# A change to a kernel

A Trainium2 kernel in raw Bass. Each change is traced through the code before it is run; then its result is given, and at the end why.

## The inputs

From the reference program:

~~~python
kernel_name = 'mk_decoder_postln_d1_seqx_r8_881c36'
~~~

The reference program's inputs, by name, type and shape:

~~~text
x: float32 [64, 128, 128]
ctx_768: float32 [64, 120, 96]
mask_BxS2_bf1: bool [64, 120]
L0_attn_Wq: float32 [128, 128]
L0_attn_Wk: float32 [128, 128]
L0_attn_Wv: float32 [128, 128]
L0_xattn_g_norm: float32 [128]
L0_xattn_null_kv: float32 [2, 64]
L0_xattn_Wq: float32 [128, 1024]
L0_xattn_Wkv: float32 [96, 2048]
L0_xattn_Wout: float32 [1024, 128]
L0_xattn_g_out: float32 [128]
L0_ffn_Wg: float32 [8, 128]
L0_ffn_W1: float32 [8, 128, 512]
L0_ffn_W2: float32 [8, 256, 128]
~~~

## The kernel

This version passes the check below. Parts that the changes do not touch are left out, as marked.

~~~python
from contextlib import ExitStack
import concourse.bass as bass
from concourse import mybir
F32 = mybir.dt.float32
F32R = mybir.dt.float32r
BF16 = mybir.dt.bfloat16
I32 = mybir.dt.int32
U8 = mybir.dt.uint8
ALU = mybir.AluOpType
ACT = mybir.ActivationFunctionType
AX_X = mybir.AxisListType.X
B, T, D = 64, 128, 128
S2, C = 120, 96
H, E = 16, 64
KEYS = S2 + 1
GB = 4
NG = B // GB
HH = H // 2
HB = HH // 2
HP = H // 2
X, K2, FI = 8, 2, 256
TOKENS = B * T
CAP = int(TOKENS * K2 * 1.25 / X)
SLOTS = X * CAP
# ... lines 25 to 27 left out
SKIP = 2 * SLOTS
EPS = 1e-5
BANK = 512
DW = D + 3
FILL_ROWS = 1024
# ... lines 33 to 44 left out
    def link(self, ins):
        ins.then_inc(self.sem, 1)
        self.n += 1
        if self.loop is None:
            self.eng.wait_ge(self.sem, self.n)
        else:
            i, start, per, _ = self.loop
            self.eng.wait_ge(self.sem, i * per + (self.n - start * per))
def wait(eng, sem, value):
    if not isinstance(value, int) or value > 0:
        eng.wait_ge(sem, value)
def decoder(nc, x, xT_in, ctxT_in, mask, wqT_s, wkT_s, wv_s, g_norm, null_kv, wq_c, wkv, wout, g_out, wgT_in, w1, w2, out):
    with ExitStack() as stack:
        def sb(name, shape, dt=F32):
            return stack.enter_context(nc.sbuf_tensor(name, shape, dt))
# ... lines 60 to 66 left out
        ps_s, ps_t, ps_v, ps_w = pair("ps_scores"), pair("ps_turned"), pair("ps_values"), pair("ps_work")
        W, F = 0, 1
        ident = sb("ident", [128, 128])
        causal = sb("causal", [T, T])
        before = sb("before", [128, 128], BF16)
        ones_b = sb("ones_b", [128, 128], BF16)
        rev = sb("rev", [128, X])
        neg_half = sb("neg_half", [128, GB])
        zeros = sb("zeros", [128, FILL_ROWS // 128, D])
        unused = sb("unused", [128, FILL_ROWS // 128, DW])
# ... lines 77 to 83 left out
        wk_hi, wk_lo = sb("wk_hi", [C, H * E], F32R), sb("wk_lo", [C, H * E], F32R)
        wv_hi, wv_lo = sb("wv_hi", [C, H * E], F32R), sb("wv_lo", [C, H * E], F32R)
        wout_sb = sb("wout_sb", [128, H * E // 128, D])
        g_col = sb("g_col", [D, 1])
        g_out_bc = sb("g_out_bc", [T, D])
# ... lines 89 to 112 left out
        V = [sb(f"V{i}", [KEYS, H, E]) for i in range(2)]
        top = sb("top", [T, 2, HB])
        shifted = [sb(f"shifted{i}", [T, 2, HB, KEYS]) for i in range(2)]
        P = [sb(f"P{i}", [T, H, KEYS]) for i in range(2)]
        PT = sb("PT", [KEYS, HH, T])
# ... lines 118 to 125 stand in the diff
        x2T = sb("x2T", [D, GB, T])
        logits = sb("logits", [T, GB, X])
        m12 = sb("m12", [T, 2, GB])
        eq, L2 = sb("eq", [T, GB, X]), sb("L2", [T, GB, X])
# ... lines 130 to 149 stand in the diff
                       out_rstd x1_rstd x1_norm x2_rstd x1_saved x1T_split ctxT_split rows_laid
                       dve_chain pool_chain act_chain waited""".split():
            s[name] = sem(name)
        with ExitStack() as early:
# ... lines 154 to 156 left out
            wq_f, wk_f, wv_f = eb("wq_f", [D, H * E]), eb("wk_f", [C, H * E]), eb("wv_f", [C, H * E])
# ... lines 158 to 162 left out
        def part_of(flat, at, *shape):
            return flat[:, at:at + shape[0] * shape[1]].rearrange("p (r n) -> p r n", n=shape[1])
# ... lines 165 to 172 left out
        routed_last = flat_k[:, 4 * SG:4 * SG + K2 * GB * DW].rearrange("p (j b n) -> p j b n", j=K2, b=GB)
# ... lines 174 to 176 left out
        r3 = [r1, r2, x1, x_raw]
# ... lines 178 to 198 left out
        every, early_three, last_one = slice(0, GB), slice(0, GB - 1), slice(GB - 1, GB)
        def all_groups(eng, group, chain=None, links=0):
# ... lines 201 to 209 left out
        def alone(eng):
            eng.sem_inc(s["waited"], 1)
# ... lines 212 to 216 left out
        def _(sp):
# ... lines 218 to 222 left out
            sp.dma_start(wk_f[:], wkv[:, 0:H * E]).then_inc(s["wk_in"], 16)
# ... lines 224 to 226 left out
            for half in range(2):
                sp.dma_start(mask_u8[B * half:B * (half + 1), :], mask).then_inc(s["mask_in"], 16)
                sp.dma_start(null_k[E * half:E * (half + 1), :], null_kv[0].rearrange("(e o) -> e o", o=1)).then_inc(s["mask_in"], 16)
            sp.dma_start(wv_f[:], wkv[:, H * E:2 * H * E]).then_inc(s["wv_in"], 16)
            for i in range(2):
                sp.dma_start(V[i][S2:KEYS], null_kv[1:2, :].unsqueeze(1).broadcast_to([1, H, E])).then_inc(s["small_in"], 16)
            sp.dma_start(wgT[:], wgT_in).then_inc(s["small_in"], 16)
            sp.dma_start(g_out_bc[:], g_out.rearrange("(o d) -> o d", o=1).broadcast_to([T, D])).then_inc(s["small_in"], 16)
            sp.dma_start(wout_sb[:], wout.rearrange("(j p) d -> p j d", p=128)).then_inc(s["wout_in"], 16)
            def preset_slots():
                sp.wait_ge(s["unused_set"], 1)
                for z in range(0, SLOTS, FILL_ROWS):
                    sp.dma_start(xs_d[z:z + FILL_ROWS].rearrange("(p r) d -> p (r d)", p=128),
                                 unused[:].rearrange("p r d -> p (r d)")).then_inc(s["xs_filled"], 16)
# ... lines 241 to 328 left out
        def _(pool):
# ... lines 330 to 334 left out
            def split_ctx(g):
                pool.wait_ge(s["ctx_in"], g * 16 + 16)
                alone(pool)
                pool.tensor_copy(ctxT_hi[:], ctxT[:]).then_inc(s["ctx_hi_set"], 1)
                pool.wait_ge(s["ctx_hi_set"], g + 1)
                alone(pool)
                pool.tensor_tensor(ctxT_lo[:], ctxT[:], ctxT_hi[:].bitcast(F32), ALU.subtract).then_inc(s["ctxT_split"], 1)
            def select(g):
                alone(pool)
                of = ident_b[:, g * GB:(g + 1) * GB] if isinstance(g, int) else ident_b[:, bass.ds(g * GB, GB)]
                pool.tensor_copy(sel[:], of.unsqueeze(2).broadcast_to([128, GB, T])).then_inc(s["sel_set"], 1)
            chain.link(pool.memset(causal[:], 0.0))
            pool.affine_select(out=causal[:], in_=causal[:], pattern=[[-1, T]], compare_op=ALU.is_ge,
# ... lines 348 to 350 left out
            chain.link(pool.memset(ident_b[:], 0.0))
            for half in range(2):
# ... lines 353 to 360 stand in the diff
                chain.link(pool.memset(t[:], 1.0))
            chain.link(pool.affine_select(out=before[:], in_=before[:], pattern=[[1, 128]], compare_op=ALU.is_gt,
                                          fill=0.0, base=0, channel_multiplier=-1))
            for e in range(X):
# ... lines 365 to 374 stand in the diff
                rsqrt(rs1[:], mv1[:, :, 1], lnt[:, 0, :]).then_inc(s["x1_rstd"], 1)
            def self_scale(g):
                var = mv1[:, :, 1]
                pool.wait_ge(s["x1_rstd"], g + 1)
                chain.link(pool.tensor_tensor(lnt[:, 1, :], rs1[:], rs1[:], ALU.mult))
                chain.link(pool.tensor_tensor(lnt[:, 2, :], lnt[:, 1, :], var, ALU.mult))
                rsqrt(rn1[:, 1, :], lnt[:, 2, :], lnt[:, 0, :]).then_inc(s["x1_norm"], 1)
# ... lines 382 to 386 left out
            alone(pool)
            pool.tensor_tensor(wv_lo[:], wv_f[:], wv_hi[:].bitcast(F32), ALU.subtract).then_inc(s["wv_split"], 1)
            def norm_probs(m, par, half):
                pool.wait_ge(s["totals_done"], m)
                alone(pool)
                part = P[par][:, HH * half:HH * (half + 1), :]
                pool.tensor_tensor(part, part, rec[half][:].unsqueeze(2).broadcast_to([T, HH, KEYS]),
                                   ALU.mult).then_inc(s["probs_normed"], 1)
            def scatter(b, rows=routed):
                for j in range(2):
                    pool.indirect_dma_start(
                        out=xs_d, out_offset=bass.IndirectOffsetOnAxis(ap=(slot if rows is routed else slot_last)[:, j, b:b + 1], axis=0),
                        in_=rows[:, j, b, :], in_offset=None, bounds_check=SLOTS - 1,
                        oob_is_err=False).then_inc(s["scattered"], 16)
            def group(g):
                for k in range(GB):
# ... lines 403 to 406 left out
                    if k == 3 and more(g):
                        self_rstd(g + 1)
                        pool.wait_ge(s["v_done"], GB * g + GB)
# ... lines 410 to 416 stand in the diff
                        scatter(k)
# ... lines 418 to 421 left out
                    if k == 0 and places(g):
                        pool.wait_ge(s["slots_done"], g - 1)
                        pool.wait_ge(s["rows_laid"], g - 1)
                        pool.wait_ge(s["xs_filled"], 16 * SLOTS // FILL_ROWS)
                        alone(pool)
                        scatter(0)
                    if k == 1 and routes(g):
                        pool.wait_ge(s["r2_var"], g)
                        rsqrt(rs2[:], mv2[:, :, 1], lne2[:]).then_inc(s["x2_rstd"], 1)
                    if 1 <= k <= 2 and places(g):
                        scatter(k)
                    if k == 2 and (not isinstance(g, int) or g < NG):
                        if routes(g):
                            pool.wait_ge(s["r2_done"], GB * g)
                        alone(pool)
                        pool.tensor_copy(x1_late[:], x1[:, 1:GB, :]).then_inc(s["x1_saved"], 1)
                    if k == 3 and routes(g) and more(g):
# ... lines 439 to 441 left out
                        alone(pool)
                        pool.tensor_copy(routed[:, :, :, 0:D], x2[:].unsqueeze(1).broadcast_to([T, 2, GB, D])).then_inc(s["rows_laid"], 1)
# ... lines 444 to 450 stand in the diff
            for j in range(K2):
                chain.link(pool.memset(routed_last[:, j, :, D + 2], float(1 - j)))
            pool.wait_ge(s["slots_done"], NG - 1)
            pool.wait_ge(s["rows_laid"], NG - 1)
# ... lines 455 to 461 stand in the diff
            scatter(2)
            scatter(3)
            pool.wait_ge(s["slots_done"], NG)
# ... lines 465 to 467 left out
            pool.wait_ge(s["slots_done"], NG + 1)
# ... lines 469 to 472 left out
            def expert_pair(i):
                for u in range(2 * GPX):
                    t = 2 * GPX * i + u
                    pool.wait_ge(s["y_kept"], t + 1)
                    alone(pool)
                    for r in range(4):
                        pool.indirect_dma_start(
                            out=ys_d, out_offset=bass.IndirectOffsetOnAxis(ap=xg[u % RING][:, r, D:D + 1].bitcast(I32), axis=0),
                            in_=yg[u % 2][:, r, :], in_offset=None, bounds_check=TOKENS * K2 - 1,
# ... lines 482 to 485 left out
            def token_groups(i):
                for u in range(TRING):
# ... lines 488 to 491 left out
                    rsqrt(rs3[u][:], mv3[u][:, :, 1], lne3[u % 2]).then_inc(s["r3_rstd"], 1)
# ... lines 493 to 498 left out
        def _(act):
            def copy(dst, src, **kw):
                return nc.scalar.activation(dst, src, ACT.Copy, **kw)
            def self_AV(g):
                act.wait_ge(s["sA_done"], g + 1)
                copy(sA[:].rearrange("p b t -> p (b t)"), ps_w[:, F, :]).then_inc(s["sA_kept"], 1)
                act.wait_ge(s["sV_done"], g + 1)
                copy(sV[:].rearrange("p b t -> p (b t)"), ps_w[:, W, :]).then_inc(s["sV_kept"], 1)
            def self_exp(g):
                act.wait_ge(s["sS_masked"], g + 1)
                for b in range(GB):
                    last = nc.scalar.activation(sP[:, b, :], sS[:, b, :], ACT.Exp, bias=s_nmax[:, b:b + 1],
                                                accum_out=s_sum[:, b:b + 1])
                last.then_inc(s["sP_done"], 1)
            def self_PT(g):
                act.wait_ge(s["sPT_done"], g + 1)
                copy(sPT[:].rearrange("p b t -> p (b t)"), ps_w[:, F, :]).then_inc(s["sPT_kept"], 1)
            def turn_x1(g):
                act.wait_ge(s["x1T_done"], g + 1)
                copy(x1T_hi[:].rearrange("p b t -> p (b t)"), ps_w[:, F, :]).then_inc(s["x1T_kept"], 1)
            def keep_kq(g, parts, bank=bank):
                for i in parts:
                    act.wait_ge(s["a_done"], g * H + (i + 1))
# ... lines 522 to 536 left out
            def exp_half(cnt, k, half):
                act.wait_ge(s["shifted_done"], cnt + (half + 1))
# ... lines 539 to 542 left out
                act.wait_ge(s["PT_done"], cnt + (half - 1))
                copy(PT[:].rearrange("p h t -> p (h t)"), ps_t[:KEYS].rearrange("p b n -> p (b n)")).then_inc(s["PT_kept"], 1)
# ... lines 545 to 550 stand in the diff
                    cnt = 2 * GB * g + 2 * k
                    if k == 0 and c:
# ... lines 553 to 557 left out
                        if isinstance(g, int) and g == 0:
                            keep_kq(0, range(HP + HB, H), first_bank)
                    if k == 3 and routes(g):
                        act.wait_ge(s["logits_done"], g)
                        copy(logits[:].rearrange("p b e -> p (b e)"), ps_w[:, F, 0:GB * X]).then_inc(s["logits_kept"], 1)
                    if p:
                        keep_PT(cnt, 0)
                    if c:
                        ahead = isinstance(g, int) and g == 0 and k == 0
                        if ahead:
                            exp_half(cnt, k, 0)
                        act.wait_ge(s["v_done"], GB * g + (k + 1))
# ... lines 570 to 575 stand in the diff
                        self_exp(g + 1)
                    if p:
# ... lines 578 to 582 left out
                    if k == 2 and routes(g):
                        act.wait_ge(s["x2T_done"], g)
                        copy(x2T[:].rearrange("p b t -> p (b t)"), ps_w[:, W, :]).then_inc(s["x2T_kept"], 1)
# ... lines 586 to 596 left out
                    if k == 3 and more(g):
                        keep_kq(g + 1, range(7, H))
                    if k == 3 and routes(g) and more(g):
                        keep_ex(g)
            def keep_ex(g, of=every):
                act.wait_ge(s["dlt_done"], g)
                nc.scalar.activation(ex[:, of], dlt[:, of], ACT.Exp).then_inc(s["ex_done"], 1)
# ... lines 604 to 609 stand in the diff
            copy(routed[:, 0, :, 0:D], x2[:])
# ... lines 611 to 616 stand in the diff
                act.wait_ge(s["x2_done"], count)
                act.wait_ge(s["scores_done"], last_half)
                copy(routed_last[:, 0, of, 0:D], x2[:, of])
                act.wait_ge(s["x2T_done"], count)
                copy(x2T[:, of].rearrange("p b t -> p (b t)"), x2T_from[:, 0:n * T]).then_inc(s["x2T_kept"], 1)
                act.wait_ge(s["logits_done"], count)
                act.wait_ge(s["picked_done"], count - 1)
                copy(logits[:, of].rearrange("p b e -> p (b e)"), logits_from[:, 0:n * X]).then_inc(s["logits_kept"], 1)
                copy(routed_last[:, 1, of, 0:D], x2[:, of]).then_inc(s["rows_laid"], 1)
            keep_route(NG, early_three, ps_s[:, 0, :], ps_s[:, 1, :])
            keep_ex(NG, early_three)
# ... lines 628 to 630 left out
            nc.scalar.activation(lnt[:, 2, :], ex[:], ACT.Gelu).then_inc(s["act_chain"], 1)
# ... lines 632 to 671 left out
        def _(dve):
            chain = Chain(dve, s["dve_chain"])
            v = nc.vector
            dve.wait_ge(s["zero_set"], 1)
            v.tensor_scalar(unused[:, :, D:D + 1].bitcast(I32), unused[:, :, D:D + 1], 1.0, float(SKIP), ALU.mult,
                            ALU.add).then_inc(s["unused_set"], 1)
            dve.wait_ge(s["setup_qk"], 1)
            v.tensor_scalar(wqk[:], ps_s[:, 1, 0:D], float(D) ** -0.5, None, ALU.mult).then_inc(s["setup_done"], 1)
            dve.wait_ge(s["wk_his"], 1)
            v.tensor_tensor(wk_lo[:], wk_f[:], wk_hi[:].bitcast(F32), ALU.subtract).then_inc(s["wk_split"], 1)
            dve.wait_ge(s["wq_in"], 16 * 2)
            v.tensor_scalar(wq_f[:], wq_f[:], g_col[:, 0:1], float(E) ** -0.5, ALU.mult, ALU.mult).then_inc(s["wq_scaled"], 1)
            def self_mask(g):
# ... lines 685 to 687 left out
                v.tensor_reduce(s_nmax[:], sS[:], AX_X, ALU.max, negate=True).then_inc(s["sS_masked"], 1)
# ... lines 689 to 696 left out
            def self_stats(g):
                dve.wait_ge(s["r1_done"], g + 1)
                for b in range(GB):
                    last = v.bn_stats(st6[:, b, :], r1[:, b, :])
                chain.link(last)
                alone(dve)
                for b in range(GB):
                    last = v.bn_aggr(mv1[:, b, :], st6[:, b, :])
                last.then_inc(s["r1_var"], 1)
            def x1T_rest(g):
                dve.wait_ge(s["x1T_kept"], g + 1)
                v.tensor_tensor(x1T_lo[:].rearrange("p b t -> p (b t)"), ps_w[:, F, :],
                                x1T_hi[:].rearrange("p b t -> p (b t)").bitcast(F32), ALU.subtract).then_inc(s["x1T_split"], 1)
            def self_apply(g):
                dve.wait_ge(s["x1_rstd"], g + 1)
                for b in range(GB):
                    last = v.tensor_scalar(x1[:, b, :], r1[:, b, :], mv1[:, b, 0:1], rs1[:, b:b + 1],
                                           ALU.subtract, ALU.mult)
# ... lines 715 to 718 left out
            v.tensor_tensor(wq_lo[:], wq_f[:], wq_hi[:].bitcast(F32), ALU.subtract).then_inc(s["wq_split"], 1)
            dve.wait_ge(s["mask_in"], 16 * 4)
            chain.link(v.tensor_copy(mask_f[:], mask_u8[:]))
            v.tensor_scalar(mask_b[:, 0:S2], mask_f[:], 1.0, -MASKED, ALU.subtract, ALU.mult).then_inc(s["mask_set"], 1)
            v.tensor_copy(kT[:, :, :, S2:KEYS], null_k[:].unsqueeze(1).unsqueeze(1).broadcast_to([128, HP, GB, 1])).then_inc(s["null_set"], 1)
# ... lines 724 to 726 left out
            x1T_rest(0)
            dve.wait_ge(s["consts"], 1)
# ... lines 729 to 736 stand in the diff
                dve.wait_ge(s["scores_done"], cnt + (half + 1))
                scores = heads4(ps_s, T, KEYS)
                chain.link(v.tensor_reduce(top[:], scores, AX_X, ALU.max))
                if p:
                    dve.wait_ge(s["probs_done"], cnt + (half - 1))
                v.tensor_tensor(shifted[half][:], scores, top[:].unsqueeze(3).broadcast_to([T, 2, HB, KEYS]),
                                ALU.subtract).then_inc(s["shifted_done"], 1)
            def sum_probs(m, par, half):
                dve.wait_ge(s["probs_done"], m)
                part = P[par][:, HH * half:HH * (half + 1), :]
                chain.link(v.tensor_reduce(total[half][:], part, AX_X, ALU.add))
                wait(dve, s["probs_normed"], m - 2)
                v.reciprocal(rec[half][:], total[half][:]).then_inc(s["totals_done"], 1)
            def route_top2(g, of=every, picks=(0, 1)):
                n = of.stop - of.start
                dve.wait_ge(s["logits_kept"], g)
                revs = rev[:].unsqueeze(1).broadcast_to([T, n, X])
                for j in picks:
                    src = logits[:, of] if j == 0 else L2[:, of]
                    chain.link(v.tensor_reduce(m12[:, j, of], src, AX_X, ALU.max))
                    chain.link(v.tensor_tensor(eq[:, of], src, m12[:, j, of].unsqueeze(2).broadcast_to([T, n, X]), ALU.is_equal))
                    chain.link(v.tensor_tensor(eq[:, of], eq[:, of], revs, ALU.mult))
                    chain.link(v.tensor_reduce(r12[:, j, of], eq[:, of], AX_X, ALU.max))
                    chain.link(v.tensor_tensor(oh[:, j, of], r12[:, j, of].unsqueeze(2).broadcast_to([T, n, X]), revs, ALU.is_equal))
                    if j == 0:
                        chain.link(v.scalar_tensor_tensor(L2[:, of], oh[:, 0, of], MASKED, logits[:, of], ALU.mult, ALU.add))
                if 1 in picks:
                    v.tensor_tensor(picked[:, of], oh[:, 0, of], oh[:, 1, of], ALU.add).then_inc(s["picked_done"], 1)
                    v.tensor_tensor(dlt[:, of], m12[:, 1, of], m12[:, 0, of], ALU.subtract).then_inc(s["dlt_done"], 1)
            def route_ranks(g, of=every, ranks_from=ps_w[:, F, :]):
# ... lines 767 to 769 left out
                chain.link(v.tensor_tensor(pos[:, of], ranks[:, 0:n, :], taken[:].unsqueeze(1).broadcast_to([T, n, X]), ALU.add))
                v.tensor_tensor(taken[:], taken[:], ranks[:, n, :], ALU.add).then_inc(s["rank_read"], 1)
            def route_slots(g, of=every):
                n = of.stop - of.start
                rows, places_to = (routed, slot) if of is every else (routed_last, slot_last)
# ... lines 775 to 811 stand in the diff
                alone(dve)
                last = v.bn_aggr(mv2[:, j, :], st_o[:])
# ... lines 814 to 817 left out
            def out_apply(g, of=every):
                dve.wait_ge(s["x2_rstd"], g)
                if of is not last_one and (not isinstance(g, int) or g >= 2):
                    dve.wait_ge(s["rows_laid"], g - 1)
                    dve.wait_ge(s["x2_saved"], g * 16 - 16)
                for b in range(of.start, of.stop):
                    last = v.tensor_scalar(x2[:, b, :], r2[:, b, :], mv2[:, b, 0:1], rs2[:, b:b + 1],
                                           ALU.subtract, ALU.mult)
                last.then_inc(s["x2_done"], 1)
            def group(g):
                for k in range(GB):
# ... lines 829 to 831 left out
                        sum_probs(cnt, (k + 1) % 2, 1)
                    if k == 3 and more(g):
# ... lines 834 to 843 stand in the diff
                    if k == 1 and more(g):
                        self_mask(g + 1)
# ... lines 846 to 864 left out
            def x1_of(g, k):
# ... lines 866 to 878 stand in the diff
            out_apply(NG + 1, last_one)
            route_ranks(NG, early_three)
            route_slots(NG, early_three)
            route_top2(NG + 1, last_one)
            dve.wait_ge(s["rank_done"], NG + 1)
            v.tensor_tensor(pos[:, last_one], ps_v[:, 0, 0:X].unsqueeze(1), taken[:].unsqueeze(1),
                            ALU.add).then_inc(s["rank_read"], 1)
            route_slots(NG + 1, last_one)
            def rows_lo(t):
                dve.wait_ge(s["xg_hi_kept"], t + 1)
                v.tensor_tensor(xgT_lo[:], ps_t[:, 0, :], xgT_hi[:].bitcast(F32), ALU.subtract).then_inc(s["xg_lo_kept"], 1)
            def weights_lo(e, par):
                dve.wait_ge(s["w1_hi_kept"], e + 1)
                alone(dve)
                one = slice(e, e + 1) if isinstance(e, int) else bass.ds(e, 1)
                v.tensor_tensor(w1_lo[par][:], w1_all[:, one].rearrange("p o f -> p (o f)"), w1_hi[par][:].bitcast(F32),
                                ALU.subtract).then_inc(s["w_split"], 1)
            def keep_y(t, u):
# ... lines 897 to 899 left out
                chain.link(v.tensor_tensor(yg[u % 2], ps_s[:, u % 2, :].rearrange("p (r d) -> p r d", r=4),
                                           xg[u % RING][:, :, D + 1:D + 2].broadcast_to([128, 4, D]), ALU.mult))
                for r in range(4):
                    last = v.scalar_tensor_tensor(yg[u % 2][:, r, :], xg[u % RING][:, r, 0:D], xg[u % RING][:, r, D + 2:D + 3],
                                                  yg[u % 2][:, r, :], ALU.mult, ALU.add)
                last.then_inc(s["y_kept"], 1)
            def expert_pair(i):
                for u in range(2 * GPX):
# ... lines 908 to 910 left out
                    v.tensor_tensor(hid[u % 2], act_u, ps_w[:], ALU.mult).then_inc(s["hid_done"], 1)
# ... lines 912 to 929 left out
            def minus_mean(t, u):
                dve.wait_ge(s["r3_rstd"], t + 1)
                v.scalar_tensor_tensor(nb3[u][:], mv3[u][:, :, 0], -1.0, rs3[u][:], ALU.mult, ALU.mult).then_inc(s["nb_set"], 1)
            def token_groups(i):
                for u in range(TRING):
# ... lines 935 to 938 left out
                    v.tensor_tensor(r3[u][:], yb[u][:, :, 0, :], yb[u][:, :, 1, :], ALU.add).then_inc(s["r3_summed"], 1)
# ... lines 940 to 956 left out
        def _(pe):
            mm = nc.tensor.matmul
            def turn(dst, src):
                rows = src.shape[0]
# ... lines 961 to 965 left out
            def self_AV(g):
                pe.wait_ge(s["xT_in"], g * 16 + 16)
                mm(ps_w[:, F, :], wqk[:], xT[:].rearrange("p b t -> p (b t)"), start=True, stop=True).then_inc(s["sA_done"], 1)
# ... lines 969 to 993 left out
            def project(g, parts, bank=bank):
                for i in parts:
                    if i >= 4 and not (bank is first_bank and i in (12, 13)):
                        pe.wait_ge(s["a_kept"], g * H + (i - 3 if bank is not first_bank or i < 12 else i - 5))
                    if i < HP:
                        at = slice(2 * E * i, 2 * E * (i + 1))
# ... lines 1000 to 1002 left out
                    else:
                        at = slice(2 * E * (i - HP), 2 * E * (i - HP + 1))
# ... lines 1005 to 1008 left out
            mm(ps_s[:, 1, 0:D], wqT_a[:], wkT_a[:], start=True, stop=True).then_inc(s["setup_qk"], 1)
# ... lines 1010 to 1020 left out
            mm(ps_s[:, 0, 0:1], before[:], ones_b[:, 0:1], start=True, stop=True).then_inc(s["token_no"], 1)
# ... lines 1022 to 1050 left out
            def combine():
                for j in range(8):
                    last = mm(ps_w[:, W, 0:D], OT[:, j, :], wout_sb[:, j, :], start=(j == 0), stop=(j == 7))
                last.then_inc(s["wout_done"], 1)
# ... lines 1055 to 1068 left out
            def group(g):
                for k in range(GB):
                    c, p, q = live(g, k)
                    cnt = 2 * GB * g + 2 * k
                    done = GB * g + k
                    if p:
                        pe.wait_ge(s["probs_normed"], cnt - 1)
                        wait(pe, s["PT_kept"], cnt - 2)
                        if k == 0 and c:
                            pe.wait_ge(s["a_kept"], g * H + (H - 2))
                        turn_probs((k + 1) % 2, 0)
                    if c:
                        if k == 0:
                            first = isinstance(g, int) and g == 0
                            pe.wait_ge(s["a_kept"], HP + HB if first else g * H + H)
                            pe.wait_ge(s["sel_set"], g + 1)
                        wait(pe, s["shifted_done"], cnt)
# ... lines 1086 to 1097 left out
                    if p or q:
                        wait(pe, s["OT_kept"], cnt - 2)
                    if k == 0 and isinstance(g, int) and g == 0:
                        project(0, range(HP + HB, H), first_bank)
# ... lines 1102 to 1106 left out
                                       (wv_hi[:, BANK * j:BANK * (j + 1)], wv_lo[:, BANK * j:BANK * (j + 1)]))
                        last.then_inc(s["v_done"], 1)
# ... lines 1109 to 1115 stand in the diff
                    if k == 2 and more(g):
                        self_PV(g + 1)
                    if k == 3 and not more(g):
                        pe.wait_ge(s["shifted_done"], cnt + 1)
# ... lines 1120 to 1122 left out
                    if p:
                        if c:
                            pe.wait_ge(s["v_kept"], done + 1)
# ... lines 1126 to 1129 left out
                    if c and not (k == 3 and not more(g)):
                        if k == 0 and isinstance(g, int) and g == 0:
                            pe.wait_ge(s["a_kept"], H)
                        pe.wait_ge(s["shifted_done"], cnt + 1)
# ... lines 1134 to 1136 left out
                        if k == 3 and more(g):
                            if routes(g):
                                pe.wait_ge(s["logits_kept"], g)
# ... lines 1140 to 1146 stand in the diff
                    if k == 1 and more(g):
# ... lines 1148 to 1154 stand in the diff
                        weigh((k + 1) % 2, 1, 0, HB)
                        if k == 3 and more(g):
                            pe.wait_ge(s["ctxT_split"], g + 2)
                            project(g + 1, range(0, 2))
                        weigh((k + 1) % 2, 1, HB, HH)
# ... lines 1160 to 1180 stand in the diff
            pe.wait_ge(s["probs_normed"], last_half)
            turn_probs((B - 1) % 2, 1)
            pe.wait_ge(s["PT_kept"], last_half)
# ... lines 1184 to 1190 stand in the diff
                    mm(ps_v[:, 1, :].rearrange("p (a n) -> p a n", a=4), ones_b[:],
                       before[:].unsqueeze(1).broadcast_to([128, 4, 128]), start=True, stop=True)
# ... lines 1193 to 1202 left out
            turn_part(NG, early_three, ps_s[:, 0, :])
            spin(2)
            logits_part(NG, early_three, ps_s[:, 1, :])
# ... lines 1206 to 1208 left out
            for b in range(GB):
                for a in range(min(b + 1, GB - 1)):
                    last = mm(ps_w[:, F, X * b:X * (b + 1)], (before if a == b else ones_b)[:], picked[:, a, :],
# ... lines 1212 to 1231 left out
            def up(t, u):
# ... lines 1233 to 1236 left out
                for b in range(4):
                    ps = ps_v if b < 2 else ps_w
# ... lines 1239 to 1243 left out
            def down(t, u):
# ... lines 1245 to 1248 left out
                for r in range(4):
                    for j in range(2):
                        last = mm(ps_s[:, u % 2, D * r:D * (r + 1)], hid[u % 2][:, j, 128 * r:128 * (r + 1)], w2_e[e][:, j, :],
# ... lines 1252 to 1267 left out
            with pe.Fori(1, X // 2 - 1) as i:
                expert_pair(i)
# ... lines 1270 to 1276 stand in the diff
    from concourse import mybir as _mybir
    from concourse.bass_utils import run_bass_kernel_spmd as _run
# ... lines 1279 to 1303 left out
    args.append(nc.dram_tensor("out_0_dram", (B, T, D), F32, kind="ExternalOutput").ap())
# ... lines 1305 to 1307 left out
~~~

## The check

Each version is built for the chip and then run in the instruction-level simulator with its race detector on. The run must end, and the outputs must be finite and agree with the reference within bounds. A version can fail by a data race, a semaphore race, a deadlock, NaN or inf, wrong values, a read of memory that it has not written, or a refusal by the build. The simulator fills memory that was never written with NaN and refuses most reads of bytes that still belong to an earlier tile.

## Change 1, to the kernel above

~~~diff
--- before.py
+++ after.py
@@ -118,8 +118,9 @@
         total = [sb(f"total{i}", [T, HH]) for i in range(2)]
         rec = [sb(f"rec{i}", [T, HH]) for i in range(2)]
         OT = sb("OT", [128, 8, T])
-        st_o, mv_o, rs_o, lne_o = sb("st_o", [T, 6]), sb("mv_o", [T, 2]), sb("rs_o", [T, 1]), sb("lne_o", [T, 1])
-        centred = sb("centred", [T, D])
+        st_o, sq_o, rs_o, lne_o = sb("st_o", [T, 6]), sb("sq_o", [T, 1]), sb("rs_o", [T, 1]), sb("lne_o", [T, 1])
+        squares, wmean = sb("squares", [T, D]), sb("wmean", [128, H * E // 128])
+        scaled = sb("scaled", [T, D])
         r2, mv2, rs2, lne2 = sb("r2", [T, GB, D]), sb("mv2", [T, GB, 2]), sb("rs2", [T, GB]), sb("lne2", [T, GB])
         routed = sb("routed", [T, 2, GB, DW])
         x2 = sb("x2", [T, GB, D])
@@ -130,20 +131,17 @@
         r12 = sb("r12", [T, 2, GB])
         oh = sb("oh", [T, 2, GB, X])
         picked = sb("picked", [T, GB, X], BF16)
-        dlt, ex, gate = sb("dlt", [T, GB]), sb("ex", [T, GB]), sb("gate", [T, 2, GB])
-        pos, taken = sb("pos", [T, GB, X]), sb("taken", [T, X])
-        at = sb("at", [T, 2, GB, X])
-        place, first, over = sb("place", [T, 2, GB]), sb("first", [T, 2, GB]), sb("over", [T, 2, GB])
-        slot_f = sb("slot_f", [T, 2, GB])
+        dlt, ex, gate = sb("dlt", [T, GB]), sb("ex", [T, GB]), sb("gate", [T, GB])
+        pos, taken, limit = sb("pos", [T, GB, X]), sb("taken", [T, X]), sb("limit", [T, X])
+        at, over = sb("at", [T, 2, GB, X]), sb("over", [T, GB, X])
         slot, slot_last = sb("slot", [T, 2, GB], I32), sb("slot_last", [T, 2, GB], I32)
-        result_row = sb("result_row", [T, 2, GB])
         s = {}
         for name in """self_in small_in causal_set wq_in wk_in wv_in wout_in ffn_in mask_in ident_set unused_set rows_set token_no zero_set consts setup_qk setup_done
                        mask_set mask_lower null_set wq_scaled wq_his wq_split wk_his wk_split wv_split ctx_hi_set sel_set
                        x_in xT_in ctx_in xs_filled ys_filled x2_saved scattered
                        scores_done v_done PT_done a_done pv_done wout_done
                        sA_done sV_done sS_done sPT_done sPV_done x1T_done x2T_done logits_done rank_done
-                       shifted_done totals_done out_centred out_var r2_done
+                       shifted_done totals_done out_scaled out_var wout_set r2_done
                        sS_masked r1_done r1_var x1_done x2_done picked_done rank_read slots_done dlt_done r2_var
                        probs_done probs_normed v_kept PT_kept a_kept OT_kept
                        sA_kept sV_kept sP_done sPT_kept x1T_kept x2T_kept logits_kept ex_done
@@ -353,8 +351,7 @@
                 chain.link(pool.affine_select(out=ident_b[:], in_=ident_b[:], pattern=[[-1, B]], compare_op=ALU.not_equal,
                                               fill=1.0, base=-B * half, channel_multiplier=1))
             chain.link(pool.memset(zeros[:], 0.0))
-            chain.link(pool.memset(unused[:], 0.0))
-            pool.memset(taken[:], 0.0).then_inc(s["zero_set"], 1)
+            pool.memset(unused[:], 0.0).then_inc(s["zero_set"], 1)
             split_ctx(0)
             select(0)
             for t in (before, ones_b):
@@ -365,10 +362,12 @@
                 chain.link(pool.memset(rev[:, e:e + 1], float(X - e)))
             for j in range(2):
                 chain.link(pool.memset(routed[:, j, :, D + 2], float(1 - j)))
+            chain.link(pool.tensor_scalar(taken[:], rev[:], -float(CAP), float(X * CAP), ALU.mult, ALU.add))
+            chain.link(pool.tensor_scalar(limit[:], rev[:], -float(CAP), float((X + 1) * CAP), ALU.mult, ALU.add))
             pool.memset(top[:], 0.0).then_inc(s["consts"], 1)
-            def rsqrt(dst, var, plus):
+            def rsqrt(dst, var, plus, of=1.0):
                 alone(pool)
-                chain.link(pool.tensor_scalar(plus, var, EPS, None, ALU.add))
+                chain.link(pool.tensor_scalar(plus, var, of, EPS, ALU.mult, ALU.add))
                 return pool.tensor_tensor(dst, plus, neg_half[:, 0:dst.shape[1]], ALU.pow)
             def self_rstd(g):
                 pool.wait_ge(s["r1_var"], g + 1)
@@ -410,7 +409,7 @@
                         split_ctx(g + 1)
                     if q:
                         pool.wait_ge(s["out_var"], GB * g + (k - 1))
-                        rsqrt(rs_o[:], mv_o[:, 1:2], lne_o[:]).then_inc(s["out_rstd"], 1)
+                        rsqrt(rs_o[:], sq_o[:], lne_o[:], 1.0 / D).then_inc(s["out_rstd"], 1)
                     if c:
                         norm_probs(cnt + 1, k % 2, 0)
                     if k == 3 and places(g):
@@ -444,7 +443,7 @@
             all_groups(pool, group, chain, POOL_LINKS)
             norm_probs(2 * GB * NG, (B - 1) % 2, 1)
             pool.wait_ge(s["out_var"], B - 1)
-            rsqrt(rs_o[:], mv_o[:, 1:2], lne_o[:]).then_inc(s["out_rstd"], 1)
+            rsqrt(rs_o[:], sq_o[:], lne_o[:], 1.0 / D).then_inc(s["out_rstd"], 1)
             pool.wait_ge(s["r2_var"], NG)
             rsqrt(rs2[:, early_three], mv2[:, early_three, 1], lne2[:, early_three]).then_inc(s["x2_rstd"], 1)
             pool.wait_ge(s["scores_done"], 2 * GB * NG)
@@ -455,7 +454,7 @@
             pool.wait_ge(s["xs_filled"], 16 * SLOTS // FILL_ROWS)
             scatter(0)
             pool.wait_ge(s["out_var"], B)
-            rsqrt(rs_o[:], mv_o[:, 1:2], lne_o[:]).then_inc(s["out_rstd"], 1)
+            rsqrt(rs_o[:], sq_o[:], lne_o[:], 1.0 / D).then_inc(s["out_rstd"], 1)
             scatter(1)
             pool.wait_ge(s["r2_var"], NG + 1)
             rsqrt(rs2[:, last_one], mv2[:, last_one, 1], lne2[:, last_one]).then_inc(s["x2_rstd"], 1)
@@ -545,6 +544,10 @@
             def keep_OT(cnt, half):
                 act.wait_ge(s["pv_done"], cnt + (half - 1))
                 copy(OT[:, HB * half:HB * (half + 1), :].rearrange("p j t -> p (j t)"), ps_v[:, half, :]).then_inc(s["OT_kept"], 1)
+            def square_out(n):
+                act.wait_ge(s["wout_done"], n)
+                wait(act, s["out_rstd"], n - 1)
+                nc.scalar.activation(squares[:], ps_w[:, W, 0:D], ACT.Square, accum_out=sq_o[:]).then_inc(s["out_var"], 1)
             def group(g):
                 for k in range(GB):
                     c, p, q = live(g, k)
@@ -570,6 +573,8 @@
                         copy(V[k % 2][:S2], ps_v[:S2].rearrange("p b (h e) -> p (b h) e", e=E)).then_inc(s["v_kept"], 1)
                         if not ahead:
                             exp_half(cnt, k, 0)
+                    if q:
+                        square_out(GB * g + (k - 1))
                     if p:
                         keep_OT(cnt, 0)
                     if k == 1 and more(g):
@@ -604,6 +609,7 @@
             all_groups(act, group)
             last_half = 2 * GB * NG
             keep_PT(last_half, 0)
+            square_out(B - 1)
             keep_OT(last_half, 0)
             act.wait_ge(s["x2_done"], NG - 1)
             act.wait_ge(s["scattered"], 32 * GB * (NG - 2))
@@ -611,6 +617,7 @@
             copy(routed[:, 1, :, 0:D], x2[:]).then_inc(s["rows_laid"], 1)
             keep_PT(last_half, 1)
             keep_OT(last_half, 1)
+            square_out(B)
             keep_ex(NG - 1)
             def keep_route(count, of, x2T_from, logits_from):
                 n = of.stop - of.start
@@ -729,8 +736,8 @@
             dve.wait_ge(s["token_no"], 1)
             for b in range(GB):
                 for j in range(2):
-                    last = v.tensor_scalar(result_row[:, j, b:b + 1], ps_s[:, 0, 0:1], float(K2 * B), float(K2 * b + j),
-                                           ALU.mult, ALU.add)
+                    last = v.tensor_scalar(routed[:, j, b, D:D + 1].bitcast(I32), ps_s[:, 0, 0:1], float(K2 * B),
+                                           float(K2 * (b - GB) + j), ALU.mult, ALU.add)
             last.then_inc(s["rows_set"], 1)
             dve.wait_ge(s["rows_set"], 1)
             def shift(c, cnt, half, p):
@@ -775,37 +782,32 @@
                 dve.wait_ge(s["ex_done"], g)
                 dve.wait_ge(s["rank_read"], g)
                 dve.wait_ge(s["rows_laid"], g)
-                chain.link(v.tensor_scalar(gate[:, 0, of], ex[:, of], 1.0, None, ALU.add))
+                chain.link(v.tensor_scalar(gate[:, of], ex[:, of], 1.0, None, ALU.add))
+                chain.link(v.tensor_tensor(over[:, of], pos[:, of], limit[:].unsqueeze(1).broadcast_to([T, n, X]), ALU.is_ge))
+                v.reciprocal(rows[:, 0, of, D + 1], gate[:, of])
+                chain.link(v.scalar_tensor_tensor(pos[:, of], over[:, of], float(SKIP), pos[:, of], ALU.mult, ALU.add))
+                v.tensor_tensor(rows[:, 1, of, D + 1], ex[:, of], rows[:, 0, of, D + 1], ALU.mult)
                 chain.link(v.tensor_tensor(at[:, :, of], oh[:, :, of], pos[:, of].unsqueeze(1).broadcast_to([T, 2, n, X]), ALU.mult))
-                chain.link(v.reciprocal(gate[:, 0, of], gate[:, 0, of]))
-                chain.link(v.tensor_reduce(place[:, :, of], at[:, :, of], AX_X, ALU.add))
-                chain.link(v.tensor_tensor(gate[:, 1, of], ex[:, of], gate[:, 0, of], ALU.mult))
-                v.tensor_scalar(first[:, :, of], r12[:, :, of], -float(CAP), float(X * CAP), ALU.mult, ALU.add)
-                chain.link(v.tensor_scalar(over[:, :, of], place[:, :, of], float(CAP), None, ALU.is_ge))
-                chain.link(v.tensor_tensor(slot_f[:, :, of], first[:, :, of], place[:, :, of], ALU.add))
-                v.tensor_scalar(rows[:, :, of, D + 1], gate[:, :, of], 1.0, None, ALU.mult)
-                v.tensor_scalar(rows[:, :, of, D].bitcast(I32), result_row[:, :, of], 1.0, None, ALU.mult)
-                v.scalar_tensor_tensor(places_to[:, :, of], over[:, :, of], float(SKIP), slot_f[:, :, of],
-                                       ALU.mult, ALU.add).then_inc(s["slots_done"], 1)
+                v.tensor_scalar(rows[:, :, of, D].bitcast(I32), routed[:, :, of, D].bitcast(I32), float(K2 * GB), None, ALU.add)
+                v.tensor_reduce(places_to[:, :, of], at[:, :, of], AX_X, ALU.add).then_inc(s["slots_done"], 1)
                 dve.wait_ge(s["slots_done"], g)
-                if of is every:
-                    chain.link(v.tensor_scalar(result_row[:], result_row[:], float(K2 * GB), None, ALU.add))
-            def out_stats(g, k):
+            def centre_wout():
+                dve.wait_ge(s["wout_in"], 16)
+                chain.link(v.tensor_reduce(wmean[:], wout_sb[:], AX_X, ALU.add))
+                chain.link(v.tensor_scalar(wmean[:], wmean[:], -1.0 / D, None, ALU.mult))
+                v.tensor_tensor(wout_sb[:], wout_sb[:], wmean[:].unsqueeze(2).broadcast_to([128, H * E // 128, D]),
+                                ALU.add).then_inc(s["wout_set"], 1)
+            def out_scale(g, k):
                 dve.wait_ge(s["wout_done"], GB * g + (k - 1))
-                chain.link(v.bn_stats(st_o[:], ps_w[:, W, 0:D]))
-                alone(dve)
-                v.bn_aggr(mv_o[:], st_o[:]).then_inc(s["out_var"], 1)
-                dve.wait_ge(s["out_var"], GB * g + (k - 1))
-                v.scalar_tensor_tensor(centred[:], ps_w[:, W, 0:D], mv_o[:, 0:1], g_out_bc[:], ALU.subtract,
-                                       ALU.mult).then_inc(s["out_centred"], 1)
+                v.tensor_tensor(scaled[:], ps_w[:, W, 0:D], g_out_bc[:], ALU.mult).then_inc(s["out_scaled"], 1)
             def out_residual(g, k):
                 dve.wait_ge(s["out_rstd"], GB * g + (k - 1))
-                dve.wait_ge(s["out_centred"], GB * g + (k - 1))
+                dve.wait_ge(s["out_scaled"], GB * g + (k - 1))
                 if k == 3:
                     dve.wait_ge(s["x1_saved"], g + 1)
                 res = x1[:, 0, :] if k == 2 else x1_of(g, k)
                 j = (k + 2) % GB
-                v.scalar_tensor_tensor(r2[:, j, :], centred[:], rs_o[:, 0:1], res, ALU.mult,
+                v.scalar_tensor_tensor(r2[:, j, :], scaled[:], rs_o[:, 0:1], res, ALU.mult,
                                        ALU.add).then_inc(s["r2_done"], 1)
                 dve.wait_ge(s["r2_done"], GB * g + (k - 1))
                 chain.link(v.bn_stats(st_o[:], r2[:, j, :]))
@@ -834,10 +836,12 @@
                         self_stats(g + 1)
                     if c:
                         shift(c, cnt, 0, p)
+                    if k == 0 and isinstance(g, int) and g == 0:
+                        centre_wout()
                     if k == 2 and routes(g):
                         out_apply(g)
                     if q:
-                        out_stats(g, k)
+                        out_scale(g, k)
                     if k == 3 and more(g):
                         dve.wait_ge(s["x1_saved"], g + 1)
                         self_apply(g + 1)
@@ -866,13 +870,13 @@
                 return x1_late[:, {3: 0, 0: 1, 1: 2}[k], :]
             all_groups(dve, group, chain, DVE_LINKS)
             sum_probs(2 * GB * NG, (B - 1) % 2, 1)
-            out_stats(NG, 0)
+            out_scale(NG, 0)
             route_top2(NG - 1)
             out_residual(NG, 0)
             route_ranks(NG - 1)
             route_slots(NG - 1)
             out_apply(NG, early_three)
-            out_stats(NG, 1)
+            out_scale(NG, 1)
             route_top2(NG, early_three, (0,))
             out_residual(NG, 1)
             route_top2(NG, early_three, (1,))
@@ -1109,7 +1113,10 @@
                     if k == 1 and more(g):
                         pe.wait_ge(s["sV_kept"], g + 2)
                     if q:
-                        wait(pe, s["out_centred"], done - 2)
+                        wait(pe, s["out_scaled"], done - 2)
+                        wait(pe, s["out_var"], done - 2)
+                        if k == 2 and isinstance(g, int) and g == 0:
+                            pe.wait_ge(s["wout_set"], 1)
                         combine()
                     if k == 1 and more(g):
                         self_S(g + 1)
@@ -1140,7 +1147,8 @@
                             turn_x1(g + 1)
                     if k == 0 and more(g):
                         if q:
-                            pe.wait_ge(s["out_centred"], done - 1)
+                            pe.wait_ge(s["out_scaled"], done - 1)
+                            pe.wait_ge(s["out_var"], done - 1)
                         if places(g):
                             pe.wait_ge(s["rank_read"], g - 1)
                         self_AV(g + 1)
@@ -1148,7 +1156,8 @@
                         self_PT(g + 1)
                     if k == 2 and routes(g):
                         if q:
-                            pe.wait_ge(s["out_centred"], done - 1)
+                            pe.wait_ge(s["out_scaled"], done - 1)
+                            pe.wait_ge(s["out_var"], done - 1)
                         turn_x2(g)
                     if p:
                         pe.wait_ge(s["PT_kept"], cnt)
@@ -1160,21 +1169,22 @@
                     if k == 3 and more(g):
                         pe.wait_ge(s["x1T_split"], g + 2)
                         if q:
-                            pe.wait_ge(s["out_centred"], done - 1)
+                            pe.wait_ge(s["out_scaled"], done - 1)
+                            pe.wait_ge(s["out_var"], done - 1)
                         project(g + 1, range(2, H))
             pe.wait_ge(s["wv_split"], 2)
             pe.wait_ge(s["rows_set"], 1)
             pe.wait_ge(s["mask_set"], 1)
             pe.wait_ge(s["null_set"], 1)
             pe.wait_ge(s["small_in"], 16 * 4)
-            pe.wait_ge(s["wout_in"], 16)
             all_groups(pe, group)
             last_half = 2 * GB * NG
             pe.wait_ge(s["probs_normed"], last_half - 1)
             pe.wait_ge(s["PT_kept"], last_half - 2)
             turn_probs((B - 1) % 2, 0)
             pe.wait_ge(s["OT_kept"], last_half - 2)
-            pe.wait_ge(s["out_centred"], B - 2)
+            pe.wait_ge(s["out_scaled"], B - 2)
+            pe.wait_ge(s["out_var"], B - 2)
             combine()
             pe.wait_ge(s["PT_kept"], last_half - 1)
             weigh((B - 1) % 2, 0, 0, HH)
@@ -1184,7 +1194,8 @@
             weigh((B - 1) % 2, 1, 0, HH)
             rank(NG - 1)
             pe.wait_ge(s["OT_kept"], last_half)
-            pe.wait_ge(s["out_centred"], B - 1)
+            pe.wait_ge(s["out_scaled"], B - 1)
+            pe.wait_ge(s["out_var"], B - 1)
             combine()
             def spin(n):
                 for _ in range(n):
@@ -1270,7 +1281,7 @@
             expert_pair(X // 2 - 1)
             down(X * GPX - 1, 2 * GPX - 1)
 POOL_LINKS = 9
-DVE_LINKS = 50
+DVE_LINKS = 42
 def kernel(**inputs):
     import numpy as _np
     import concourse.bacc as _bacc
~~~

### Trace

1. The diff in order.
 - SBUF: `mv_o`, `centred`, `place`, `first`, `slot_f`, `result_row` go. `sq_o`, `squares`, `wmean`, `scaled`, `limit` come, `gate` shrinks and `over` becomes [T,GB,X].
 - Semaphores: `out_centred` becomes `out_scaled`, and `wout_set` is new.
 - Pool: the `taken` memset goes, `taken` and `limit` are built from `rev`, and `rsqrt` gains `of`.
 - ACT: `square_out` reads `ps_w[:, W, 0:D]`, writes `sq_o` and increments `out_var`.
 - DVE: row numbers live in column D of `routed`. `route_slots` is rewritten. `centre_wout` and `out_scale` are new.
 - PE: waits on `out_scaled`, `out_var` and `wout_set`; the `wout_in` wait goes.
 - `DVE_LINKS` goes from 50 to 42.

2. Space and count of semaphores. Per partition, `squares` adds 512 B, `wmean` 32, `limit` 32 and `over` 96. Four 32 B tensors go, `gate` loses 16 and the smaller statistic 4. `scaled` replaces `centred`. Growth is about 524 B; the total cannot be formed. One more semaphore is net growth of one.

3. Centring. `wmean` is the sum of each `wout` row over D, times -1/D, then added to `wout_sb`. Then OT @ wout has zero mean over D, so variance is sum of squares / D. `rsqrt(rs_o[:], sq_o[:], lne_o[:], 1.0 / D)` computes `sq*1/128 + EPS`, power -0.5. Other calls have `of=1.0`. The residual takes out·g_out·rstd + res. Same mathematics.

4. Is `wout_sb` ready? DVE waits `wout_in` 16, links the reduce and the scale, and the last add increments `wout_set`. PE's first combine has `done - 1` = 1 at g=0, k=2, where `pe.wait_ge(s["wout_set"], 1)` stands. DVE reaches `centre_wout` at g=0, k=0 after shift half 0, which needs only the first scores. Closed.

5. `taken` and `limit`. CAP = 8192·2·1.25/8 = 2560. rev[e] = 8-e, so taken[e] = -2560(8-e)+20480 = 2560e, and limit[e] = 2560(e+1). `rev` writes are linked, and DVE waits `consts`, incremented by a later Pool instruction after both links. No surviving reader needs `taken` at `zero_set`: the visible reader there uses `unused`. Closed.

6. `route_slots` numbers. pos = rank + base; over = pos >= limit is the old place >= CAP. Added SKIP = 40960 puts an overflowing pos beyond SLOTS-1 = 20479. `at` selects one expert, and its sum is the slot, exact in fp32 and converted to I32. In `at` the chosen entry alone can carry SKIP. The result equals the old one, except that an overflow slot's base differs by nothing.

7. `route_slots` ordering. `gate` is linked before `reciprocal`; `over` is linked before the update of `pos`. The `reciprocal` into `rows[:, 0, of, D + 1]` is followed by a linked `scalar_tensor_tensor`, and the Trainium skill calls VectorE a strict FIFO, with an intervening op removing the stale read. The product reading that column comes after the link. `at` is linked before the reduce. `slots_done` sits on the last DVE instruction and is waited. Closed.

8. Row numbers. Setup stores 128t + 2(b-4) + j in `routed[..., D]`. The first call, g=1, adds 8 and gives 128t + 2b + j, group 0. After `route_slots(NG-1)` the offset is 8(NG-2). The tail reads `routed` without changing it and adds 8, so both `early_three` and `last_one` get 8(NG-1), group NG-1. Does anything overwrite column D? Pool and ACT write 0:D, the memset writes D+2, and the scatter only reads. The in-place write stands after `rows_laid`, as the old write to that column did. First read is behind `rows_set`. Closed.

9. Chain count. Old `route_slots` linked 7 plus 1 for `result_row`; new links 4: minus 4. `out_stats` linked `bn_stats` once in each of four k; `out_scale` links none: minus 4. 50-8 = 42. `centre_wout` adds two links only at integer g=0, before the loop; `link` uses `i * per + (self.n - start * per)`, which carries any earlier surplus. Pool's `rsqrt` keeps one link, so 9 holds.

10. `out_var` and `sq_o`. Only ACT increments `out_var` now. First trip n=1: waits `wout_done` 1, no `out_rstd` wait, writes `sq_o`. Pool waits `out_var` 1 and increments `out_rstd` 1. For n=2, ACT waits `out_rstd` 1, so Pool's read of `sq_o` is finished. `scaled` is written and read by DVE, with `out_scaled` waited before the residual. Closed.

11. Does PE overwrite bank W too soon? Combine n waits both counts at n-1 (`done - 2`). At k=0, 2 and 3, before `self_AV`, `turn_x2` and `project`, both are waited at `done - 1` = n. Tail: B-2, then B-1. Every printed PE wait on `out_centred` gained its partner. Closed.

12. Deadlock in the loop. ACT at step k waits `wout_done` after `exp_half(cnt, k, 0)` and the copy of V. PE's combine comes after `v_done` and needs `OT_kept` cnt-2 and the counts of the previous step. At k=1 it needs `sV_kept` g+2. ACT's call of `self_AV` is left out, but `self_exp(g + 1)` at k=1 depends on it through the scores, and follows `square_out` directly with `keep_OT`; the slot before it in the k=1 body holds none, so that call precedes. PE's later wait on `out_var` at k=0 asks ACT for `keep_PT(cnt, 0)`, `exp_half` and V, all fed by earlier PE work. Closed on the printed lines.

13. Deadlock at the tail. `square_out(B)` now stands before `keep_ex(NG - 1)`, which `route_slots(NG - 1)` needs. Combine B needs `rank(NG - 1)` issued, thus `picked_done` from `route_top2(NG - 1)`, ahead of that on DVE; `OT_kept` last_half; `out_scaled` and `out_var` B-1. None needs `ex_done`. `square_out(B)` waits `out_rstd` B-1, Pool's first tail `rsqrt`. Then Pool's `slots_done` NG-1, scatter(0), and `out_var` B already met. No cycle.

14. Bank W read by two engines. Both `square_out` and `out_scale` wait `wout_done` n and then read `ps_w[:, W, 0:D]`; nothing orders them. The Trainium skill's PSUM page says ScalarE-read with VectorE-read on one bank and quadrant raises a collision on the chip. Is this a race for the check? Both are reads, neither changes bytes, and the check runs in a simulator. Whether its bank conflict rule counts two reads is not shown. This remains a real hardware hazard and an open risk.

15. Operands. `tensor_reduce` adds fp32 into an I32 output. The output is four bytes, so precision is not narrowed to 16 bits; whether the builder objects to integer output of an add reduce is not shown. ACT Square with `accum_out` reads PSUM and writes fp32 SBUF. Pool touches SBUF only. `out_scale` has one PSUM input. Legal.

16. Weighing. Values, counts, waits and ordering close. Two risks stay: the unordered pair of reads of bank W (first, if counted), and the I32 reduce. The riskiest new access, the rewrite of `sq_o`, is closed by `wait(act, s["out_rstd"], n - 1)`. The forecast is that it passes, with B the likeliest failure.

Verdict before the run: it passes the check (chance of passing: 70 in 100).

### Result

The version was refused by the build.

~~~text
ValueError: Not accumulating in float32! This might be a precision bug. Fix or silence `with nc.allow_low_precision(reason=...):`
  line 871, in _: all_groups(dve, group, chain, DVE_LINKS)
  line 204, in all_groups: group(g)
  line 864, in group: route_slots(g - 1)
  line 792, in route_slots: v.tensor_reduce(places_to[:, :, of], at[:, :, of], AX_X, ALU.add).then_inc(s["slots_done"], 1)
~~~

## Trying a fix

Steps 15 and 16 left this open: line 792, in `route_slots`, sums `at` into `places_to`, an I32 tensor, and the build demands a float32 accumulator. The repair needs an fp32 sum, a linked conversion to I32, and one more link in `DVE_LINKS`. No other printed add reduce has this slip.

~~~diff
--- before.py
+++ after.py
@@ -135,4 +135,5 @@
         pos, taken, limit = sb("pos", [T, GB, X]), sb("taken", [T, X]), sb("limit", [T, X])
         at, over = sb("at", [T, 2, GB, X]), sb("over", [T, GB, X])
+        slot_f = sb("slot_f", [T, 2, GB])
         slot, slot_last = sb("slot", [T, 2, GB], I32), sb("slot_last", [T, 2, GB], I32)
         s = {}
@@ -790,5 +791,6 @@
                 chain.link(v.tensor_tensor(at[:, :, of], oh[:, :, of], pos[:, of].unsqueeze(1).broadcast_to([T, 2, n, X]), ALU.mult))
                 v.tensor_scalar(rows[:, :, of, D].bitcast(I32), routed[:, :, of, D].bitcast(I32), float(K2 * GB), None, ALU.add)
-                v.tensor_reduce(places_to[:, :, of], at[:, :, of], AX_X, ALU.add).then_inc(s["slots_done"], 1)
+                chain.link(v.tensor_reduce(slot_f[:, :, of], at[:, :, of], AX_X, ALU.add))
+                v.tensor_copy(places_to[:, :, of], slot_f[:, :, of]).then_inc(s["slots_done"], 1)
                 dve.wait_ge(s["slots_done"], g)
             def centre_wout():
@@ -1282,5 +1284,5 @@
             down(X * GPX - 1, 2 * GPX - 1)
 POOL_LINKS = 9
-DVE_LINKS = 42
+DVE_LINKS = 43
 def kernel(**inputs):
     import numpy as _np
~~~

The reduce now ends in fp32 and the copy converts exact whole numbers to I32, so the refusal goes. The link orders the copy after the sum, and 43 counts the fifth link of `route_slots`. `slot_f` adds 32 bytes per partition to a total not shown. The unordered reads of bank W by `square_out` and `out_scale` stay as a possible second fault. A pass is likely. Chance of passing: 77 in 100.

The patched version failed with a data race.

~~~text
PsumBankConflict: PSUM bank conflict (core 0): Activation READ(ps_work) and the earlier DVE READ(ps_work) both use PSUM bank 6, partitions 0-31, and nothing orders them: the earlier instruction is DVE instruction #60 and engine Activation is only synchronized with DVE instructions through #59. Two engines may not access one 2048-byte PSUM bank within the same 32-partition quadrant at the same time, reads included and whether or not their bytes overlap (here partitions 0-127 on DVE and 0-127 on Activation): the bank is one single-ported RAM per partition and the hardware does not arbitrate. On trn2 the NEFF runs to completion and NRT reports TRAINIUM_NC_ERROR_TYPE_PSUM_COLLISION (NRT_EXEC_COMPLETED_WITH_ERR, code 1004), a colliding read can return corrupted data and a colliding Activation or DVE write is mostly dropped; measured for every pairing of a PE write, an Activation read or write and a DVE read or write in one block, clean across quadrants and across banks. Order the two with a semaphore wait, or put them on different banks. (neuron-cc's scheduler fences such pairs, in a pass
~~~

### A second try, on top of the first

The build now accepts the sum, so the first fault is gone and the one it hid shows. The simulator reports Activation READ(ps_work) and DVE READ(ps_work) on bank 6, partitions 0-31, unordered; the message is cut at its end. `square_out` and `out_scale` both wait for `wout_done`, then read `ps_w[:, W, 0:D]`. The change added the ACT reader. The reads need an order. `square_out` increments `out_var` on completion, so `out_scale` can wait for the same count. The opposite order would close a cycle at the tail: `square_out(B)` stands before `keep_ex(NG - 1)`, while `out_scale(NG, 1)` follows `route_slots(NG - 1)`, which waits for that `ex_done`. The next `square_out` read is already ordered: `combine` waits for `out_scaled`.

~~~diff
--- before.py
+++ after.py
@@ -802,4 +802,5 @@
             def out_scale(g, k):
                 dve.wait_ge(s["wout_done"], GB * g + (k - 1))
+                dve.wait_ge(s["out_var"], GB * g + (k - 1))
                 v.tensor_tensor(scaled[:], ps_w[:, W, 0:D], g_out_bc[:], ALU.mult).then_inc(s["out_scaled"], 1)
             def out_residual(g, k):
~~~

Every `out_scale`, in the loop and at the tail, now starts after the matching `square_out` has finished reading bank W. ACT reaches `square_out` through `exp_half(cnt, k, 0)`, whose `shift` DVE issues before `out_scale`, and `self_exp` comes after it, so no cycle shows in the printed lines. Left-out ACT waits and another hidden fault are the remaining risks. No link or tensor is added. A pass is likely. Chance of passing: 80 in 100.

The patched version passed the check.

The pass confirms both patches together: the fp32 sum with its conversion, and the order on bank W; the patched version was not run on a chip. Both faults are cured. The two reads lose an overlap that the bank does not allow, and `out_scale` now also waits behind ACT's earlier work of that step. Its `wout_done` wait became redundant, since `square_out` waits for the same count.

## Why change 1 failed

The rule comes from the message: the build refuses an add reduction that does not accumulate in float32, unless `nc.allow_low_precision` silences the check. Before change 1 the reduction went into F32 `place`, and a `scalar_tensor_tensor`, which is not a reduction, wrote the I32 slots.

The second rule is that two engines may not use one PSUM bank and quadrant together, reads included. Before the change both reads after `wout_done` were on DVE.

On a chip. The build refuses this version, so no program exists and nothing reaches a chip.

The trace in hindsight. Step 15 went wrong. It noted that the builder's view of an integer output was not shown, yet closed with "Legal", leaning on "precision is not narrowed to 16 bits". The diff showed the contrast: the removed reduce wrote an F32 tensor, the new one an I32 tensor. Step 6 proved the sums exact, but that does not answer a check on dtype. Step 16 ranked this risk second, though a refusal by the build comes before any simulation. Its statement that "ordering" closes was false as well, since the two reads of step 14 had no order.

Step 14's suspicion was right. It found both reads unordered and named the rule for the chip, but left open whether the simulator counts two reads. The first try's run shows that it does. A hazard that breaks a stated rule of the chip should have lowered the chance of passing below 70.

The link arithmetic of step 9 holds: 50 - 4 - 4 = 42. The patched version adds one link in `route_slots`, which makes 43.

To carry over. When a change folds a dtype conversion into an add reduction, check that the reduction's output is declared float32, or that the check is silenced on purpose with `nc.allow_low_precision`. An int32 output of the same width was refused here even though the sums fit exactly. When a change gives a PSUM bank a second reading engine, order the two reads wherever they touch the same 32-partition quadrant.
